# Rotating completion semaphores and a bound of four indirect DMAs in flight, for the logit scatter and the edge-row gathers

A Trainium2 kernel in raw Bass, reviewed for correctness before it was run.

## The reference

~~~python
import numpy as np
import jax
import jax.numpy as jnp
def _softmax(x, axis=-1):
    return jax.nn.softmax(x, axis=axis)
def _gelu(x):
    return jax.nn.gelu(x, approximate=True)
def _silu(x):
    return jax.nn.silu(x)
def _sigmoid(x):
    return jax.nn.sigmoid(x)
def _layernorm(x, axis=-1, eps=1e-05):
    m = jnp.mean(x, axis=axis, keepdims=True)
    v = jnp.var(x, axis=axis, keepdims=True)
    return (x - m) / jnp.sqrt(v + eps)
def _scatter_add(tgt, idx, src, axis=0):
    return tgt.at[idx].add(src)
def _segment_sum(src, seg, n):
    return jax.ops.segment_sum(src, seg, n)
kernel_name = 'mk_gnn_ffn_d1_gnn_r8_624727'
def setup_inputs(seed: int=0):
    np.random.seed(seed)
    _w = jnp.asarray
    def _rec_inputs():
        import jax
        import jax.numpy as jnp
        _gk = jax.random.key(seed)
        x = -0.0003713 + 1 * jax.random.normal(jax.random.fold_in(_gk, 1), (6250, 256), jnp.float32)
        _s = jax.random.randint(jax.random.fold_in(_gk, 2), (100000,), 0, 6250, jnp.int32)
        _d = jax.random.randint(jax.random.fold_in(_gk, 3), (100000,), 0, 6250, jnp.int32)
        _loop = jnp.arange(6250, dtype=jnp.int32)
        src = jnp.concatenate([_s, _d, _loop])
        dst = jnp.concatenate([_d, _s, _loop])
        _o = jnp.argsort(dst, stable=True)
        src = src[_o]
        dst = dst[_o]
        return (x, src, dst)
    x, src, dst = _rec_inputs()
    def _L0_gnn_setup():
        import jax, jax.numpy as jnp
        import numpy as np
        N = 6250
        E = 100000
        IN_DIM = 256
        HID = 64
        HEADS = 4
        NEG_SLOPE = 0.2
        def _gat_forward(x, edge_index, W, att_src, att_dst, bias):
            n = x.shape[0]
            h = (x @ W).reshape(n, HEADS, HID)
            a_src = jnp.einsum('nhf,hf->nh', h, att_src)
            a_dst = jnp.einsum('nhf,hf->nh', h, att_dst)
            loop = jnp.arange(n, dtype=edge_index.dtype)
            src = jnp.concatenate([edge_index[0], loop])
            dst = jnp.concatenate([edge_index[1], loop])
            e = jax.nn.leaky_relu(a_src[src] + a_dst[dst], NEG_SLOPE)
            m = jax.ops.segment_max(e, dst, num_segments=n)
            num = jnp.exp(e - m[dst])
            denom = jax.ops.segment_sum(num, dst, num_segments=n)
            alpha = num / denom[dst]
            msg = alpha[:, :, None] * h[src]
            out = jax.ops.segment_sum(msg, dst, num_segments=n)
            out = out.reshape(n, HEADS * HID) + bias
            return jax.nn.relu(out)
        key = jax.random.key(seed)
        k1, k2, k3, k4, k5, k6 = jax.random.split(key, 6)
        x = jax.random.normal(k1, (N, IN_DIM), dtype=jnp.float32)
        edge_index = jax.random.randint(k2, (2, E), 0, N, dtype=jnp.int64)
        W = jax.random.normal(k3, (IN_DIM, HEADS * HID), dtype=jnp.float32) / np.sqrt(IN_DIM)
        att_src = jax.random.normal(k4, (HEADS, HID), dtype=jnp.float32) / np.sqrt(HID)
        att_dst = jax.random.normal(k5, (HEADS, HID), dtype=jnp.float32) / np.sqrt(HID)
        bias = jnp.zeros((HEADS * HID,), dtype=jnp.float32)
        return {'x': x, 'edge_index': edge_index, 'W': W, 'att_src': att_src, 'att_dst': att_dst, 'bias': bias}
    _L0_gnn_all = _L0_gnn_setup()
    _L0_gnn_in = {k: v for k, v in _L0_gnn_all.items() if k in ('W', 'att_src', 'att_dst', 'bias')}
    del _L0_gnn_all
    def _L0_ffn_setup():
        import jax, jax.numpy as jnp
        import numpy as np
        C = 256
        EPS = 1e-05
        N_ITERS = 30
        def _layernorm(x, w, bias):
            mu = jnp.mean(x, axis=-1, keepdims=True)
            var = jnp.mean(jnp.square(x - mu), axis=-1, keepdims=True)
            return (x - mu) * jax.lax.rsqrt(var + EPS) * w + bias
        key = jax.random.key(seed)
        kx, kw, kb, klw, klb = jax.random.split(key, 5)
        x = jax.random.normal(kx, (8, 256, C), dtype=jnp.float32)
        bound = 1.0 / np.sqrt(C)
        W = jax.random.uniform(kw, (C, C), minval=-bound, maxval=bound, dtype=jnp.float32)
        b = jax.random.uniform(kb, (C,), minval=-bound, maxval=bound, dtype=jnp.float32)
        ln_w = jnp.ones((C,), dtype=jnp.float32)
        ln_b = jnp.zeros((C,), dtype=jnp.float32)
        return {'x': x, 'ln_w': ln_w, 'ln_b': ln_b, 'W': W, 'b': b}
    _L0_ffn_all = _L0_ffn_setup()
    _L0_ffn_in = {k: v for k, v in _L0_ffn_all.items() if k in ('ln_w', 'ln_b', 'W', 'b')}
    del _L0_ffn_all
    return {'x': x, 'src': src, 'dst': dst, 'L0_gnn_W': _L0_gnn_in['W'], 'L0_gnn_att_src': _L0_gnn_in['att_src'], 'L0_gnn_att_dst': _L0_gnn_in['att_dst'], 'L0_gnn_bias': _L0_gnn_in['bias'], 'L0_ffn_ln_w': _L0_ffn_in['ln_w'], 'L0_ffn_ln_b': _L0_ffn_in['ln_b'], 'L0_ffn_W': _L0_ffn_in['W'], 'L0_ffn_b': _L0_ffn_in['b']}
def reference(x, src, dst, L0_gnn_W, L0_gnn_att_src, L0_gnn_att_dst, L0_gnn_bias, L0_ffn_ln_w, L0_ffn_ln_b, L0_ffn_W, L0_ffn_b):
    import jax
    import jax.numpy as jnp
    def _L0_gnn_ref(x, edge_index, W, att_src, att_dst, bias):
        import jax, jax.numpy as jnp
        import numpy as np
        N = 6250
        E = 100000
        IN_DIM = 256
        HID = 64
        HEADS = 4
        NEG_SLOPE = 0.2
        def _gat_forward(x, edge_index, W, att_src, att_dst, bias):
            n = x.shape[0]
            h = (x @ W).reshape(n, HEADS, HID)
            a_src = jnp.einsum('nhf,hf->nh', h, att_src)
            a_dst = jnp.einsum('nhf,hf->nh', h, att_dst)
            loop = jnp.arange(n, dtype=edge_index.dtype)
            src = jnp.concatenate([edge_index[0], loop])
            dst = jnp.concatenate([edge_index[1], loop])
            e = jax.nn.leaky_relu(a_src[src] + a_dst[dst], NEG_SLOPE)
            m = jax.ops.segment_max(e, dst, num_segments=n)
            num = jnp.exp(e - m[dst])
            denom = jax.ops.segment_sum(num, dst, num_segments=n)
            alpha = num / denom[dst]
            msg = alpha[:, :, None] * h[src]
            out = jax.ops.segment_sum(msg, dst, num_segments=n)
            out = out.reshape(n, HEADS * HID) + bias
            return jax.nn.relu(out)
        return _gat_forward(x, edge_index, W, att_src, att_dst, bias)
    def _L0_ffn_ref(x, ln_w, ln_b, W, b):
        import jax, jax.numpy as jnp
        import numpy as np
        C = 256
        EPS = 1e-05
        N_ITERS = 30
        def _layernorm(x, w, bias):
            mu = jnp.mean(x, axis=-1, keepdims=True)
            var = jnp.mean(jnp.square(x - mu), axis=-1, keepdims=True)
            return (x - mu) * jax.lax.rsqrt(var + EPS) * w + bias
        def step(h, _):
            h = h + 0.01 * jnp.tanh(h)
            h = h * jax.nn.sigmoid(h)
            h = _layernorm(h, ln_w, ln_b)
            h = jnp.einsum('bsc,dc->bsd', h, W) + b
            return (h, None)
        x, _ = jax.lax.scan(step, x, None, length=N_ITERS)
        return x
    edge_index = jnp.stack([src, dst])
    x = x + _L0_gnn_ref(_layernorm(x, axis=-1), edge_index, L0_gnn_W, L0_gnn_att_src, L0_gnn_att_dst, L0_gnn_bias)
    x = x + _L0_ffn_ref(_layernorm(x, axis=-1)[None], L0_ffn_ln_w, L0_ffn_ln_b, L0_ffn_W, L0_ffn_b)[0]
    return x
_drawn_inputs = setup_inputs
def setup_inputs(seed=0):
    import zlib
    import numpy as np
    out = dict(_drawn_inputs(seed))
    spreads = {'L0_gnn_bias': (0.0, 0.1), 'L0_ffn_ln_w': (1.0, 0.2), 'L0_ffn_ln_b': (0.0, 0.1)}
    factors = {}
    for name, (base, spread) in spreads.items():
        noise = np.random.default_rng([zlib.crc32(name.encode()), seed]).standard_normal(out[name].shape)
        drawn = base * np.exp(spread * noise) if base else spread * noise
        out[name] = jnp.asarray(drawn.astype(out[name].dtype))
    for name, factor in factors.items():
        out[name] = (out[name] * factor).astype(out[name].dtype)
    return out
~~~

## The kernel before

This version passed the check below.

Parts that the change does not touch are left out, as marked.

~~~python
import concourse.bass as bass
from concourse import mybir
from contextlib import ExitStack
F32 = mybir.dt.float32
I32 = mybir.dt.int32
U32 = mybir.dt.uint32
BF16 = mybir.dt.bfloat16
ALU = mybir.AluOpType
ACT = mybir.ActivationFunctionType
AX = mybir.AxisListType
N, C, H, HID = 6250, 256, 4, 64
E_IN = 206250
P = 128
NT = -(-N // P)
NX = NT + NT % 2
NODES = P * NT
FULL = N // NT
REST = N - FULL * NT
assert FULL == P - 1
HR = HID + 1
SUMS = H * HR
ROW = SUMS + H
T = 13
STEPS = 124
CW = T * STEPS
EPAD = P * CW
E_LAST = E_IN - (P - 1) * CW
assert 0 < E_LAST <= CW
R = 4
TURNS = STEPS // R
assert TURNS * R == STEPS
L = T + 1
SB = 403
NSB = EPAD // SB
assert NSB * SB == EPAD and NSB == 4 * P and CW == 4 * SB
NS = NT + 1
SQ = 10
assert NS % SQ == 0
QT = 7
NQ = NT // QT
assert NQ * QT == NT
NEG = -1.0e30
SLOPE = 0.2
EPS = 1e-5
PAD_DST = 8191
ITERS = 30
CH = 2
NC = NX // CH
U = 5
assert NC % U == 0 and CH == 2
HS = 100.0
class Chain:
    def __init__(self, eng, sem):
        self.eng, self.sem, self.base, self.n, self.reg = eng, sem, 0, 0, 0
    def add(self, ins):
        self.n += 1
        return ins.then_inc(self.sem, 1)
    def mark(self):
        return self.base + self.n
    def wait(self, mark=None):
        self.eng.wait_ge(self.sem, self.reg + (self.mark() if mark is None else mark))
def turns(eng, count, body, chain=None, written=1):
    for i in range(written):
        start = chain.n if chain else 0
        body(i)
    if written == count:
        return
    if chain:
        per = chain.n - start
        chain.base, chain.n = chain.base + chain.n, 0
    with eng.Fori(written, count) as i:
        if chain:
            chain.reg = (i - written) * per
        body(i)
# ... lines 75 to 77 left out
def back(i, u, lag, ring):
    turns_back = (max(lag - u, 0) + ring - 1) // ring
    if isinstance(i, int) and i < turns_back:
        return None
    return i - turns_back, u - lag + turns_back * ring
def schedule(stages, ring):
# ... lines 84 to 96 left out
def part_tiles(b):
    return b * QT, NX if b == NQ - 1 else (b + 1) * QT
def wait_count(eng, sem, count):
    if isinstance(count, int) and count <= 0:
        return
    eng.wait_ge(sem, count)
def node_rows(ap, b):
    t0, t1 = b * QT, (b + 1) * QT
# ... lines 105 to 111 left out
def build(nc, x, src, dst, gW, att_src, att_dst, gbias, ln_w, ln_b, fW, fb, out):
    dram = dict(
        srcp=nc.dram_tensor("srcp", (EPAD,), U32).ap(),
        dstp=nc.dram_tensor("dstp", (NSB, SB), I32).ap(),
        haug=nc.dram_tensor("haug", (NODES, ROW), F32).ap(),
        adn=nc.dram_tensor("adn", (NODES, 2 * H), F32).ap(),
        adz=nc.dram_tensor("adz", (EPAD + NODES, H), F32).ap(),
        sums=nc.dram_tensor("sums", (EPAD + 1, ROW), F32).ap(),
    )
    with ExitStack() as ctx:
        sb = lambda name, shape, dt=F32: ctx.enter_context(nc.sbuf_tensor(name, shape, dt))
        sem = lambda name: ctx.enter_context(nc.semaphore(name))
        res = dict(
            ident=sb("ident", [P, P]),
            ones=sb("ones", [P, P]),
            X=sb("X", [P, NX, C]),
# ... lines 128 to 132 left out
            nmr=sb("nmr", [P, NX]),
            adsum=sb("adsum", [P, NT, 2 * H]),
            eself=sb("eself", [P, NT, H]),
            end_idx=sb("end_idx", [P, NT], U32),
# ... lines 137 to 139 left out
            WT=sb("WT", [P, 2, C]),
            b100=sb("b100", [P, C]),
        )
        with ExitStack() as mid:
            sbm = lambda name, shape, dt=F32: mid.enter_context(nc.sbuf_tensor(name, shape, dt))
# ... lines 145 to 148 left out
def prepare(nc, sem, res, dram, x, src, dst, gW, att_src, att_dst, gbias, ln_w, ln_b, fW, fb):
    ident, ones, X, mv, rstd, nmr, ve = (res[n] for n in ("ident", "ones", "X", "mv", "rstd", "nmr", "ve"))
    bst, half_neg, adsum, eself = (res[n] for n in ("bst", "half_neg", "adsum", "eself"))
    end_idx, e1_idx, maskneg, WT, b100 = (res[n] for n in ("end_idx", "e1_idx", "maskneg", "WT", "b100"))
    KEEP, ZC, AD = res["KEEP"], res["ZC"], res["AD"]
    srcp, dstp, haug, adn, adz, sums = (dram[n] for n in ("srcp", "dstp", "haug", "adn", "adz", "sums"))
    RL = 6
    WID = ROW + 2 * H
    ZR = (EPAD + NODES) // P
    assert ZR * P == EPAD + NODES
    with ExitStack() as ctx:
        sb = lambda name, shape, dt=F32: ctx.enter_context(nc.sbuf_tensor(name, shape, dt))
        pb = lambda name: ctx.enter_context(nc.psum_tensor(name, [P, 512], F32))
        D = sb("D", [P, CW], I32)
# ... lines 163 to 181 left out
        JB = 4
# ... lines 183 to 187 left out
        LR = sb("LR", [P, RL, SB], I32)
# ... lines 189 to 192 left out
        ad0 = sb("ad0", [P, 2 * H])
        W = sb("W", [P, 2, C])
        W2 = sb("W2", [P, 2, WID])
        attb = sb("attb", [P, 2, C])
        wprod = sb("wprod", [P, 2, 2, C])
        gbb = sb("gbb", [P, C])
        brow = sb("brow", [P, ROW])
        fWs = sb("fWs", [P, 2, C])
        fWr = sb("fWr", [P, 2, C])
        lnwb = sb("lnwb", [P, C])
        lnbb = sb("lnbb", [P, C])
        fbc = sb("fbc", [P, 2])
        rowmean = sb("rowmean", [P, 2])
        bcol = sb("bcol", [P, 2])
        bdiag = sb("bdiag", [P, 2, P])
        xn = sb("xn", [P, 2, C])
        xT = sb("xT", [P, 2, 2, P])
        hrow = sb("hrow", [P, 2, QT, ROW])
        ps_xt = [pb(f"ps_xt{i}") for i in range(2)]
        ps_h = [pb(f"ps_h{i}") for i in range(2)]
        ps_wt = [pb(f"ps_wt{i}") for i in range(2)]
        ps_b = pb("ps_b")
        ps_last = pb("ps_last")
        s_in = sem("s_in")
        s_d = sem("s_d")
        s_x = [sem(f"s_x{b}") for b in range(NQ)]
        s_dpad = sem("s_dpad")
        s_pads = sem("s_pads")
        s_zero = sem("s_zero")
        s_xpad = sem("s_xpad")
        s_iota = sem("s_iota")
        s_dstp = sem("s_dstp")
        s_misc = sem("s_misc")
        s_lastd = sem("s_lastd")
        s_lastbc = sem("s_lastbc")
        s_cidx = sem("s_cidx")
        s_lr = [sem(f"s_lr{i}") for i in range(RL)]
        s_cnt1 = sem("s_cnt1")
        s_cnt2 = sem("s_cnt2")
        s_begin = sem("s_begin")
        s_adz0 = sem("s_adz0")
        s_scat = sem("s_scat")
        s_adn = sem("s_adn")
        s_ad0 = sem("s_ad0")
        s_raw = sem("s_raw")
        s_fill = sem("s_fill")
        s_stats = sem("s_stats")
        s_rstd = sem("s_rstd")
        s_xn = sem("s_xn")
        s_xt = sem("s_xt")
        s_xtc = sem("s_xtc")
        s_h = sem("s_h")
        s_hrow = sem("s_hrow")
        s_adsum = sem("s_adsum")
        s_hst = [sem(f"s_hst{i}") for i in range(2)]
        s_wf = sem("s_wf")
        s_wt = sem("s_wt")
        s_dprep = sem("s_dprep")
        s_pprep = sem("s_pprep")
        with nc.Block() as block:
            @block.sync
            def _(sp):
                sp.wait_ge(s_dpad, 1)
                for p0, p1 in ((0, 112), (112, P - 1)):
                    sp.dma_start(D[p0:p1, :], dst[p0 * CW:p1 * CW].rearrange("(p c) -> p c", c=CW)).then_inc(s_d, 16)
                sp.dma_start(D[P - 1:P, 0:E_LAST], dst[(P - 1) * CW:E_IN].rearrange("(a c) -> a c", a=1)).then_inc(s_d, 16)
                sp.wait_ge(s_d, 48)
                sp.dma_start(dstp.rearrange("(p b) c -> p (b c)", p=P), D[:, :]).then_inc(s_dstp, 16)
                sp.wait_ge(s_xpad, 1)
                for b in range(NQ):
                    for p0, p1, t0, t1, rows in node_rows(x, b):
                        sp.dma_start(X[p0:p1, t0:t1, :], rows).then_inc(s_x[b], 16)
                sp.wait_ge(s_zero, 1)
                for q in range(4):
                    sp.dma_start(adz.rearrange("(p c) h -> p (c h)", p=P)[:, q * ZR:(q + 1) * ZR],
                                 raw[:, 0:ZR // 4 + 1, :].rearrange("p c h -> p (c h)")[:, 0:ZR]).then_inc(s_adz0, 16)
                sp.wait_ge(s_pads, 1)
                even = E_IN // P * P
                sp.dma_start(srcp[0:even].rearrange("(p c) -> p c", p=P), src[0:even].rearrange("(p c) -> p c", p=P)).then_inc(s_misc, 16)
                sp.dma_start(srcp[even:E_IN].rearrange("(a c) -> a c", a=1), src[even:E_IN].rearrange("(a c) -> a c", a=1)).then_inc(s_misc, 16)
                sp.dma_start(srcp[E_IN:EPAD].rearrange("(a c) -> a c", a=1), pads[:, :]).then_inc(s_misc, 16)
                sp.dma_start(sums[EPAD:EPAD + 1, :], nullrow[:, :]).then_inc(s_misc, 16)
                for b in range(NQ):
                    sp.wait_ge(s_hrow, (b + 1) * QT)
                    sp.dma_start(haug.rearrange("(p i) c -> p i c", i=NT)[:, b * QT:(b + 1) * QT, :],
                                 hrow[:, b % 2, :, :]).then_inc(s_hst[b % 2], 16)
                sp.wait_ge(s_adsum, NT)
                sp.dma_start(adn.rearrange("(p i) c -> p i c", i=NT), adsum[:, :, :]).then_inc(s_adn, 16)
                sp.wait_ge(s_scat, 16 * NT)
                sp.dma_start(raw[:, :, :], adz[0:EPAD, :].rearrange("(p c) h -> p c h", c=CW)).then_inc(s_raw, 16)
                sp.wait_ge(s_hst[0], 16 * ((NQ + 1) // 2))
                sp.wait_ge(s_hst[1], 16 * (NQ // 2))
                sp.wait_ge(s_misc, 16 * 4)
            @block.scalar
            def _(act):
                act.dma_start(W[:, :, :], gW.rearrange("(k p) n -> p k n", p=P)).then_inc(s_in, 16)
                act.dma_start(attb[:, 0, :], att_src.rearrange("h f -> (h f)").partition_broadcast(P)).then_inc(s_in, 16)
                act.dma_start(attb[:, 1, :], att_dst.rearrange("h f -> (h f)").partition_broadcast(P)).then_inc(s_in, 16)
                act.dma_start(gbb[:, :], gbias.partition_broadcast(P)).then_inc(s_in, 16)
                act.dma_start(fWs[:, :, :], fW.rearrange("(k p) n -> p k n", p=P)).then_inc(s_in, 16)
                act.dma_start(lnwb[:, :], ln_w.partition_broadcast(P)).then_inc(s_in, 16)
                act.dma_start(lnbb[:, :], ln_b.partition_broadcast(P)).then_inc(s_in, 16)
                with nc.allow_non_contiguous_dma(reason="a bias as a column"):
                    act.dma_start(fbc[:, :], fb.rearrange("(k p) -> p k", p=P)).then_inc(s_in, 16)
                def normalise(t):
                    if t >= 2:
                        act.wait_ge(s_xt, t - 1)
                    act.wait_ge(s_rstd, t + 1)
                    nc.scalar.activation(xn[:, t % 2, :], X[:, t, :], ACT.Identity,
                                         scale=rstd[:, t:t + 1], bias=nmr[:, t:t + 1]).then_inc(s_xn, 1)
                def copy_x(t):
                    act.wait_ge(s_xt, t + 1)
                    if t >= 2:
                        act.wait_ge(s_h, t - 1)
                    nc.scalar.activation(xT[:, t % 2, :, :], ps_xt[t % 2][:, 0:C].rearrange("p (k n) -> p k n", k=2),
                                         ACT.Copy).then_inc(s_xtc, 1)
                def copy_logits(t):
                    act.wait_ge(s_hrow, t + 1)
                    nc.scalar.activation(adsum[:, t, :], ps_h[t % 2][:, ROW:WID], ACT.Copy).then_inc(s_adsum, 1)
                for t in range(NT + 2):
                    if t < NT:
                        normalise(t)
                    if 1 <= t < NT + 1:
                        copy_x(t - 1)
                    if t >= 2:
                        copy_logits(t - 2)
            @block.gpsimd
            def _(pool):
                ch = Chain(pool, s_pprep)
                g = nc.gpsimd
# ... lines 323 to 327 left out
                g.memset(ones[:, :], 1.0).then_inc(s_iota, 1)
                g.memset(pads[:, :], 0)
                ch.add(g.memset(nullrow[:, :], 0.0))
                ch.wait()
                g.memset(nullrow[:, SUMS:ROW], NEG).then_inc(s_pads, 1)
                ch.add(g.memset(half_neg[:, :], -0.5))
                def find_rows(q):
                    pool.wait_ge(s_cidx, q + 1)
                    if q == 0:
                        pool.wait_ge(s_dstp, 16)
                    for i in range(q * SQ, (q + 1) * SQ):
                        if i >= RL:
                            pool.wait_ge(s_cnt2, i - RL + 1)
                        pool.indirect_dma_start(out=LR[:, i % RL, :], out_offset=None, in_=dstp[:, :],
                                                in_offset=bass.IndirectOffsetOnAxis(ap=cidx[:, i:i + 1], axis=0),
                                                ).then_inc(s_lr[i % RL], 16)
                def roots(b):
                    t0, t1 = b * QT, (b + 1) * QT
                    pool.wait_ge(s_stats, b + 1)
                    ch.wait()
                    ch.add(g.tensor_tensor(rstd[:, t0:t1], ve[:, t0:t1], half_neg[:, t0:t1], ALU.pow))
                    ch.wait()
                    ch.add(g.tensor_tensor(nmr[:, t0:t1], rstd[:, t0:t1], mv[:, t0:t1, 0], ALU.mult))
                    ch.wait()
                    g.tensor_scalar(nmr[:, t0:t1], nmr[:, t0:t1], -1.0, None, ALU.mult).then_inc(s_rstd, t1 - t0)
                find_rows(0)
                roots(0)
                roots(1)
                find_rows(1)
                roots(2)
                roots(3)
                find_rows(2)
                roots(4)
                roots(5)
                find_rows(3)
                roots(6)
                find_rows(4)
                pool.wait_ge(s_adz0, 16 * 4)
                pool.wait_ge(s_begin, 1)
                for t in range(NT):
                    pool.wait_ge(s_adsum, t + 1)
                    pool.indirect_dma_start(out=adz[:, :], out_offset=bass.IndirectOffsetOnAxis(ap=begin_idx[:, t:t + 1], axis=0),
                                            in_=adsum[:, t, 0:H], in_offset=None).then_inc(s_scat, 16)
                pool.wait_ge(s_adn, 16)
                pool.indirect_dma_start(out=ad0[:, :], out_offset=None, in_=adn[:, :],
                                        in_offset=bass.IndirectOffsetOnAxis(ap=first_idx[:, 0:1], axis=0)).then_inc(s_ad0, 16)
            @block.vector
            def _(dve):
                ch = Chain(dve, s_dprep)
                v = nc.vector
                v.memset(X[96:P, REST:NX, :], 0.0)
                v.memset(X[0:96, NT:NX, :], 0.0).then_inc(s_xpad, 1)
                v.memset(raw[:, 0:ZR // 4 + 1, :], 0.0).then_inc(s_zero, 1)
                ch.add(v.memset(W2[:, :, :], 0.0))
                dve.wait_ge(s_iota, 1)
                v.tensor_copy(iota_k[:, :], iota_i[:, :])
                v.tensor_copy(nid[:, :], nid_i[:, :])
                ch.add(v.tensor_copy(part[:, :], part_i[:, :]))
                ch.wait()
                v.tensor_scalar(ident[:, :], iota_k[:, :], part[:, :], None, ALU.is_equal)
                ch.add(v.tensor_scalar(tri[:, :], iota_k[:, :], part[:, :], None, ALU.is_lt))
                dve.wait_ge(s_d, 48)
                v.tensor_copy(first[:, :], D[:, 0:1])
                ch.add(v.tensor_copy(lasts[:, :], D[:, SB - 1:CW:SB]))
                ch.wait()
                for j in range(4):
                    last = v.tensor_scalar(lastd[:, j, :], ident[:, :], lasts[:, j:j + 1], None, ALU.mult)
                last.then_inc(s_lastd, 1)
                v.tensor_copy(first_idx[:, :], first[:, :])
                dve.wait_ge(s_lastbc, 1)
                def count_blocks(q):
                    for i in range(q * SQ, (q + 1) * SQ):
                        if i >= JB:
                            dve.wait_ge(s_cnt1, i - JB + 1)
                        v.tensor_scalar(junk1[:, i % JB, :], ps_last[:, :], nid[:, i:i + 1], 0.0, ALU.is_lt, ALU.add,
                                        accum_out=cnt1[:, i:i + 1]).then_inc(s_cnt1, 1)
                    dve.wait_ge(s_cnt1, (q + 1) * SQ)
                    v.tensor_copy(cidx[:, q * SQ:(q + 1) * SQ], cnt1[:, q * SQ:(q + 1) * SQ]).then_inc(s_cidx, 1)
                def count_edges(q):
                    for i in range(q * SQ, (q + 1) * SQ):
                        dve.wait_ge(s_lr[i % RL], 16 * (i // RL + 1))
                        if i >= JB:
                            dve.wait_ge(s_cnt2, i - JB + 1)
                        v.tensor_scalar(junk2[:, i % JB, :], LR[:, i % RL, :], nid[:, i:i + 1], 0.0, ALU.is_lt, ALU.add,
                                        accum_out=cnt2[:, i:i + 1]).then_inc(s_cnt2, 1)
                def stats(b):
# ... lines 414 to 422 left out
                    ch.wait()
                    v.tensor_scalar(ve[:, t0:t1], mv[:, t0:t1, 1], EPS, None, ALU.add).then_inc(s_stats, 1)
                def rows(t):
                    b = t // QT
# ... lines 427 to 482 left out
                v.scalar_tensor_tensor(out=where[:, 0, :], in0=begin[:, 0:NT], scalar=-float(EPAD), in1=nid[:, 0:NT],
                                       op0=ALU.add, op1=ALU.subtract)
                ch.add(v.tensor_scalar(where[:, 1, :], begin[:, 1:NS], -float(EPAD + 1), None, ALU.add))
                ch.wait()
                ch.add(v.tensor_tensor(where[:, :, :], where[:, :, :], some[:, :].unsqueeze(1).to_broadcast([P, 2, NT]), ALU.mult))
                ch.wait()
                ch.add(v.scalar_tensor_tensor(out=where[:, 0, :], in0=where[:, 0, :], scalar=float(EPAD), in1=nid[:, 0:NT],
                                              op0=ALU.add, op1=ALU.add))
                v.tensor_scalar(end_idx[:, :], where[:, 1, :], float(EPAD), None, ALU.add)
                ch.wait()
                v.tensor_copy(begin_idx[:, :], where[:, 0, :]).then_inc(s_begin, 1)
# ... lines 494 to 502 left out
                ch.wait()
                v.tensor_scalar(e1_idx[:, :], e1[:, :], -1.0, None, ALU.add)
                ch.add(v.tensor_scalar(meq[:, :], ps_last[:, 3 * P:4 * P], first[:, :], None, ALU.is_equal))
                ch.wait()
                ch.add(v.tensor_tensor(meq[:, :], meq[:, :], tri[:, :], ALU.mult))
                ch.wait()
                v.tensor_scalar(maskneg[:, :], meq[:, :], -1.0, -NEG, ALU.add, ALU.mult)
                dve.wait_ge(s_adsum, NT)
                v.scalar_tensor_tensor(out=eself[:, :, :], in0=adsum[:, :, H:2 * H], scalar=SLOPE, in1=adsum[:, :, H:2 * H],
                                       op0=ALU.mult, op1=ALU.max)
                for k in range(2):
# ... lines 514 to 519 left out
                ch.wait()
                v.tensor_scalar(rowmean[:, :], rowmean[:, :], 1.0 / C, None, ALU.mult)
                ch.add(v.tensor_tensor(bcol[:, :], bcol[:, :], fbc[:, :], ALU.add))
                ch.wait()
                for k in range(2):
                    v.tensor_scalar(fWr[:, k, :], fWr[:, k, :], rowmean[:, k:k + 1], None, ALU.subtract)
                    last = v.tensor_scalar(bdiag[:, k, :], ident[:, :], bcol[:, k:k + 1], HS, ALU.mult, ALU.mult)
                last.then_inc(s_wf, 1)
# ... lines 528 to 550 left out
                def project(t):
                    pe.wait_ge(s_xtc, t + 1)
                    if t >= 2:
                        pe.wait_ge(s_adsum, t - 1)
                    for k in range(2):
                        last = mm(ps_h[t % 2][:, 0:WID], xT[:, t % 2, k, :], W2[:, k, :], start=(k == 0), stop=(k == 1))
                    last.then_inc(s_h, 1)
                pe.wait_ge(s_wf, 1)
                for t in range(NT + 1):
                    if t < NT:
                        transposes(t)
                    if t:
                        project(t - 1)
                pe.wait_ge(s_wf, 2)
                for a in range(2):
                    for k in range(2):
                        nc.tensor.transpose(ps_wt[a][:, k * P:(k + 1) * P], fWr[:, k, a * P:(a + 1) * P], ident[:, :])
                for k in range(2):
                    last = mm(ps_b[:, k * P:(k + 1) * P], ones[:, :], bdiag[:, k, :], start=True, stop=True)
                last.then_inc(s_wt, 1)
def attend(nc, sem, res, dram):
    KEEP, ZC, AD, tail = res["KEEP"], res["ZC"], res["AD"], res["tail"]
    srcp, haug, sums = dram["srcp"], dram["haug"], dram["sums"]
    with ExitStack() as ctx:
        sb = lambda name, shape, dt=F32: ctx.enter_context(nc.sbuf_tensor(name, shape, dt))
        pb = lambda name: ctx.enter_context(nc.psum_tensor(name, [P, 512], F32))
        idx = sb("idx", [P, R, T], U32)
        G = sb("G", [P, R, T, ROW])
        keep = sb("keep", [P, R, T])
        reset = sb("reset", [P, R, H * L + 1])
        z = sb("z", [P, R, H, T])
        lz = sb("lz", [P, R, H * L])
        fw = sb("fw", [P, R, H * L])
        bm = sb("bm", [P, R, H * L])
        el = sb("el", [P, R, H * L])
        decay = sb("decay", [P, R, H])
        carried = sb("carried", [P, 2, SUMS])
        MB = 6
        LEAD = 4
        ps_m = [pb(f"ps_m{i}") for i in range(MB)]
        ps_w = [pb(f"ps_w{i}") for i in range(2)]
        s_g = [sem(f"s_g{u}") for u in range(R)]
        s_idx = [sem(f"s_idx{u}") for u in range(R)]
        s_st = [sem(f"s_st{u}") for u in range(R)]
        s_init = sem("s_init")
        s_keep = sem("s_keep")
        s_el = sem("s_el")
        s_w = sem("s_w")
        s_max = sem("s_max")
        s_carried = sem("s_carried")
        s_sums = sem("s_sums")
        s_datt = sem("s_datt")
        s_tail = sem("s_tail")
        def by_head(ap):
            return ap.rearrange("p (h l) -> p h l", l=L)
        with nc.Block() as block:
            @block.sync
            def _(sp):
                def load_idx(i, u):
                    wait_count(sp, s_g[u], i * (16 * T))
                    sp.nop(nofuse=True)
                    sp.dma_start(idx[:, u, :], srcp.rearrange("(p c) -> p c", c=CW)[:, bass.ds((i * R + u) * T, T)]).then_inc(s_idx[u], 16)
                def store(i, u):
                    k = i * R + u
                    if isinstance(k, int) and k == STEPS - 1:
                        sp.wait_ge(s_max, STEPS)
                        sp.wait_ge(s_sums, STEPS)
                    else:
                        sp.wait_ge(s_carried, k + 2)
                    sp.nop(nofuse=True)
                    sp.dma_start(sums[0:EPAD, :].rearrange("(p c) f -> p c f", c=CW)[:, bass.ds(k * T, T), :],
                                 G[:, u, :, :]).then_inc(s_st[u], 16)
                with nc.allow_non_contiguous_dma(reason="a step's indices of each partition"):
                    stages = [(load_idx, 0), (store, R)]
                    turns(sp, TURNS, schedule(stages, R), written=TURNS)
                    drain(stages, R, STEPS)
                for u in range(R):
                    sp.wait_ge(s_st[u], TURNS * 16)
            @block.gpsimd
            def _(pool):
                def gather(i):
                    for u in range(R):
                        wait_count(pool, s_st[u], i * 16)
                        pool.wait_ge(s_idx[u], (i + 1) * 16)
                        pool.nop(nofuse=True)
                        for t in range(T):
                            pool.indirect_dma_start(
                                out=G[:, u, t, :], out_offset=None, in_=haug[:, :],
                                in_offset=bass.IndirectOffsetOnAxis(ap=idx[:, u, t:t + 1], axis=0),
                            ).then_inc(s_g[u], 16)
                turns(pool, TURNS, gather, written=TURNS)
            @block.scalar
            def _(act):
                def bounds(i, u):
                    k = i * R + u
                    wait_count(act, s_sums, k + 1 - R)
                    act.nop(nofuse=True)
                    nc.scalar.activation(by_head(reset[:, u, 0:H * L])[:, :, 1:L],
                                         ZC[:, bass.ds(k * T, T)].unsqueeze(1).to_broadcast([P, H, T]), ACT.Copy)
                    nc.scalar.activation(keep[:, u, :], KEEP[:, bass.ds(k * T, T)], ACT.Copy).then_inc(s_keep, 1)
                def weights(i, u):
                    act.wait_ge(s_el, i * R + (u + 1))
                    nc.scalar.activation(by_head(lz[:, (u + 1) % R, :])[:, :, 0:1], by_head(bm[:, u, :])[:, :, T:L], ACT.Copy)
                    nc.scalar.activation(ps_w[u % 2][:, 0:H * L], el[:, u, :], ACT.Exp).then_inc(s_w, 1)
                    nc.scalar.activation(decay[:, u, :].unsqueeze(2), by_head(el[:, u, :])[:, :, 0:1], ACT.Exp)
                    nc.scalar.activation(G[:, u, :, SUMS:ROW], by_head(bm[:, u, :])[:, :, 1:L].rearrange("p h t -> p t h"),
                                         ACT.Copy).then_inc(s_max, 1)
                def carry(i, u):
                    k = i * R + u
                    if isinstance(k, int) and k == 0:
                        return
                    act.wait_ge(s_sums, k)
                    act.wait_ge(s_max, k + 1)
                    for h in range(H):
                        last = nc.scalar.activation(carried[:, u % 2, h * HR:(h + 1) * HR], G[:, (u - 1) % R, T - 1, h * HR:(h + 1) * HR],
                                                    ACT.Copy, scale=decay[:, u, h:h + 1])
                    last.then_inc(s_carried, 1)
                act.wait_ge(s_init, 1)
                stages = [(bounds, 0), (weights, 1), (carry, 1)]
                turns(act, TURNS, schedule(stages, R), written=TURNS)
                drain(stages, R, STEPS)
                act.wait_ge(s_sums, STEPS)
                nc.scalar.activation(tail[:, :], G[:, R - 1, T - 1, :], ACT.Copy).then_inc(s_tail, 1)
            @block.vector
            def _(dve):
                ch = Chain(dve, s_datt)
                v = nc.vector
                v.memset(carried[:, 0, :], 0.0).then_inc(s_carried, 1)
                v.memset(reset[:, :, :], NEG)
                v.memset(lz[:, 0, :], NEG).then_inc(s_init, 1)
                dve.wait_ge(s_init, 1)
                def logit_sum(i, u):
                    k = i * R + u
                    dve.wait_ge(s_g[u], (i + 1) * (16 * T))
                    dve.nop(nofuse=True)
                    ch.add(v.tensor_tensor(z[:, u, :, :], G[:, u, :, SUMS:ROW].rearrange("p t h -> p h t"),
                                           AD[:, :, bass.ds(k * T, T)], ALU.add))
                    at["z"] = ch.mark()
                def logit_leaky(i, u):
                    ch.wait(at["z"])
                    ch.add(v.scalar_tensor_tensor(out=by_head(lz[:, u, :])[:, :, 1:L], in0=z[:, u, :, :], scalar=SLOPE,
                                                  in1=z[:, u, :, :], op0=ALU.mult, op1=ALU.max))
                    at["lz"] = ch.mark()
                def max_forward(i, u):
                    k = i * R + u
                    ch.wait(at["lz"])
                    dve.wait_ge(s_keep, k + 1)
                    wait_count(dve, s_w, k)
                    ch.add(v.tensor_tensor_scan(fw[:, u, :], reset[:, u, 0:H * L], lz[:, u, :], NEG, ALU.add, ALU.max))
                    at["fw"] = ch.mark()
                def max_backward(i, u):
                    ch.wait(at["fw"])
                    ch.add(v.tensor_tensor_scan(bm[:, u, :][:, ::-1], reset[:, u, 1:H * L + 1][:, ::-1], fw[:, u, :][:, ::-1],
                                                NEG, ALU.add, ALU.max))
                    at["bm"] = ch.mark()
                def below_max(i, u):
                    ch.wait(at["bm"])
                    v.tensor_tensor(el[:, u, :], lz[:, u, :], bm[:, u, :], ALU.subtract).then_inc(s_el, 1)
                def message(t):
                    def one(i, u):
                        if t == 0:
                            dve.wait_ge(s_w, i * R + (u + 1))
                        elif t == LEAD - 1:
                            wait_count(dve, s_sums, i * R + u)
                        w = by_head(ps_w[u % 2][:, 0:H * L])[:, :, 1 + t:2 + t].to_broadcast([P, H, HR])
                        ch.add(v.tensor_tensor(ps_m[(u * T + t) % MB][:, 0:SUMS].rearrange("p (h f) -> p h f", h=H),
                                               G[:, u, t, 0:SUMS].rearrange("p (h f) -> p h f", h=H), w, ALU.mult))
                        at["m", t] = ch.mark()
                    return one
                def add(t):
                    def one(i, u):
                        k = i * R + u
                        if t == 0:
                            dve.wait_ge(s_carried, k + 1)
                            ch.wait(at["m", 0])
# ... lines 726 to 748 left out
def scan_ffn(nc, sem, res, dram, out):
# ... lines 750 to 753 left out
    with ExitStack() as ctx:
        sb = lambda name, shape, dt=F32: ctx.enter_context(nc.sbuf_tensor(name, shape, dt))
        pb = lambda name: ctx.enter_context(nc.psum_tensor(name, [P, 512], F32))
# ... lines 757 to 768 left out
        S = sb("S", [P, 2, QT, ROW])
# ... lines 770 to 784 left out
        XB = [0, 1, 2, 0, 1]
        XD = [2, 2, 5, 3, 3]
# ... lines 787 to 819 left out
        TURNS_F = NC // U
        ALL = ITERS * NC
        def chunk_rows(ap, j):
            return ap[:, bass.ds(j * CH, CH), :].rearrange("p a c -> p (a c)")
        def iterate(eng, turn):
            turn(0, 0)
            turn(U, U)
            with eng.Fori(2, TURNS_F) as b:
                turn(b * U, b * U)
            with eng.Fori(1, ITERS) as it:
                with eng.Fori(0, TURNS_F) as b:
                    turn(it * NC + b * U, b * U)
        with nc.Block() as block:
# ... lines 833 to 847 left out
            def _(pool):
                ch = Chain(pool, s_pffn)
                g = nc.gpsimd
                pool.indirect_dma_start(out=last_row[:, :], out_offset=None, in_=sums[:, :],
                                        in_offset=bass.IndirectOffsetOnAxis(ap=e1_idx[:, 0:1], axis=0)).then_inc(s_e1, 16)
                pool.wait_ge(s_fixed, 1)
                pool.indirect_dma_start(out=sums[:, :], out_offset=bass.IndirectOffsetOnAxis(ap=e1_idx[:, 0:1], axis=0),
                                        in_=fixed[:, :], in_offset=None).then_inc(s_merged, 16)
                pool.wait_ge(s_merged, 16)
                def ends(b):
                    if b >= 2:
                        pool.wait_ge(s_agg, b - 1)
                    for j in range(QT):
                        t = b * QT + j
                        pool.indirect_dma_start(out=S[:, b % 2, j, :], out_offset=None, in_=sums[:, :],
                                                in_offset=bass.IndirectOffsetOnAxis(ap=end_idx[:, t:t + 1], axis=0),
                                                ).then_inc(s_S[b % 2], 16)
                def roots(b):
# ... lines 866 to 868 left out
                    ch.wait()
                    ch.add(g.tensor_scalar(rstd[:, t0:t1], rstd[:, t0:t1], HS, None, ALU.mult))
                    ch.wait()
                    ch.add(g.tensor_tensor(nmr[:, t0:t1], rstd[:, t0:t1], mv[:, t0:t1, 0], ALU.mult))
                    ch.wait()
                    g.tensor_scalar(nmr[:, t0:t1], nmr[:, t0:t1], -1.0, None, ALU.mult).then_inc(s_x1root, 1)
                for b in range(NQ):
                    ends(b)
# ... lines 877 to 955 left out
            def _(dve):
                ch = Chain(dve, s_dffn)
                v = nc.vector
                for h in range(H):
                    last = v.tensor_scalar(tdiag[:, h, :], ident[:, :], tail[:, SUMS + h:SUMS + h + 1], None, ALU.mult)
                last.then_inc(s_tdiag, 1)
                v.memset(Hs[:, NT:NX, :], 0.0)
# ... lines 963 to 1002 left out
                def tile_heads(ap, width):
                    return ap[:, :, 0:H * width].rearrange("p t (h f) -> p t h f", h=H)[:, :, :, 0:HID]
                def gathered(b):
                    i = b % 2
                    hs = tile_heads(Hs[:, b * QT:(b + 1) * QT, :], HID)
# ... lines 1008 to 1014 left out
                def added(b):
# ... lines 1016 to 1028 left out
                    ch.wait()
                    v.tensor_scalar(ve[:, t0:t1], mv[:, t0:t1, 1], EPS, None, ALU.add).then_inc(s_x1var, 1)
                for b in range(NQ):
                    shares(b)
                    norms(b)
                    if b:
                        added(b - 1)
                    gathered(b)
                added(NQ - 1)
                def stats(q, u):
# ... lines 1039 to 1061 left out
                AHEAD = 3
# ... lines 1063 to 1128 left out
def kernel(x, src, dst, L0_gnn_W, L0_gnn_att_src, L0_gnn_att_dst, L0_gnn_bias,
# ... lines 1130 to 1141 left out
    args = [nc.dram_tensor(n, a.shape, mybir.dt.from_np(a.dtype), kind="ExternalInput").ap() for n, a in arrays.items()]
    out = nc.dram_tensor("out", (N, C), F32, kind="ExternalOutput").ap()
# ... lines 1144 to 1146 left out
~~~

## The change

The change bounds how many indirect DMAs the gpsimd queue keeps in flight, in the scatter of per-node logits into `adz` and in the per-edge gathers from `haug`. Transfers are numbered, dealt round-robin over `FLY = 4` semaphores, and each is issued only after the previous transfer on its semaphore has completed. A semaphore value therefore names exactly which transfers have landed. Consumers that waited on one total now wait on all four semaphores, with counts derived from the transfer number.

~~~diff
--- before.py
+++ after.py
@@ -29,8 +29,9 @@
 R = 4
 TURNS = STEPS // R
 assert TURNS * R == STEPS
 L = T + 1
+FLY = 4
 SB = 403
 NSB = EPAD // SB
 assert NSB * SB == EPAD and NSB == 4 * P and CW == 4 * SB
 NS = NT + 1
@@ -230,9 +231,9 @@
         s_cnt1 = sem("s_cnt1")
         s_cnt2 = sem("s_cnt2")
         s_begin = sem("s_begin")
         s_adz0 = sem("s_adz0")
-        s_scat = sem("s_scat")
+        s_scat = [sem(f"s_scat{q}") for q in range(FLY)]
         s_adn = sem("s_adn")
         s_ad0 = sem("s_ad0")
         s_raw = sem("s_raw")
         s_fill = sem("s_fill")
@@ -277,9 +278,10 @@
                     sp.dma_start(haug.rearrange("(p i) c -> p i c", i=NT)[:, b * QT:(b + 1) * QT, :],
                                  hrow[:, b % 2, :, :]).then_inc(s_hst[b % 2], 16)
                 sp.wait_ge(s_adsum, NT)
                 sp.dma_start(adn.rearrange("(p i) c -> p i c", i=NT), adsum[:, :, :]).then_inc(s_adn, 16)
-                sp.wait_ge(s_scat, 16 * NT)
+                for q in range(FLY):
+                    sp.wait_ge(s_scat[q], 16 * ((NT - q + FLY - 1) // FLY))
                 sp.dma_start(raw[:, :, :], adz[0:EPAD, :].rearrange("(p c) h -> p c h", c=CW)).then_inc(s_raw, 16)
                 sp.wait_ge(s_hst[0], 16 * ((NQ + 1) // 2))
                 sp.wait_ge(s_hst[1], 16 * (NQ // 2))
                 sp.wait_ge(s_misc, 16 * 4)
@@ -365,10 +367,11 @@
                 pool.wait_ge(s_adz0, 16 * 4)
                 pool.wait_ge(s_begin, 1)
                 for t in range(NT):
                     pool.wait_ge(s_adsum, t + 1)
+                    wait_count(pool, s_scat[t % FLY], 16 * (t // FLY))
                     pool.indirect_dma_start(out=adz[:, :], out_offset=bass.IndirectOffsetOnAxis(ap=begin_idx[:, t:t + 1], axis=0),
-                                            in_=adsum[:, t, 0:H], in_offset=None).then_inc(s_scat, 16)
+                                            in_=adsum[:, t, 0:H], in_offset=None).then_inc(s_scat[t % FLY], 16)
                 pool.wait_ge(s_adn, 16)
                 pool.indirect_dma_start(out=ad0[:, :], out_offset=None, in_=adn[:, :],
                                         in_offset=bass.IndirectOffsetOnAxis(ap=first_idx[:, 0:1], axis=0)).then_inc(s_ad0, 16)
             @block.vector
@@ -588,9 +591,9 @@
         MB = 6
         LEAD = 4
         ps_m = [pb(f"ps_m{i}") for i in range(MB)]
         ps_w = [pb(f"ps_w{i}") for i in range(2)]
-        s_g = [sem(f"s_g{u}") for u in range(R)]
+        s_g = [sem(f"s_g{q}") for q in range(FLY)]
         s_idx = [sem(f"s_idx{u}") for u in range(R)]
         s_st = [sem(f"s_st{u}") for u in range(R)]
         s_init = sem("s_init")
         s_keep = sem("s_keep")
@@ -602,13 +605,18 @@
         s_datt = sem("s_datt")
         s_tail = sem("s_tail")
         def by_head(ap):
             return ap.rearrange("p (h l) -> p h l", l=L)
+        def gathered(eng, k):
+            for q in range(FLY):
+                eng.wait_ge(s_g[q], 16 * (((k + 1) * T - q + FLY - 1) // FLY))
         with nc.Block() as block:
             @block.sync
             def _(sp):
                 def load_idx(i, u):
-                    wait_count(sp, s_g[u], i * (16 * T))
+                    k = i * R + u
+                    if k >= R:
+                        gathered(sp, k - R)
                     sp.nop(nofuse=True)
                     sp.dma_start(idx[:, u, :], srcp.rearrange("(p c) -> p c", c=CW)[:, bass.ds((i * R + u) * T, T)]).then_inc(s_idx[u], 16)
                 def store(i, u):
                     k = i * R + u
@@ -633,12 +641,14 @@
                         wait_count(pool, s_st[u], i * 16)
                         pool.wait_ge(s_idx[u], (i + 1) * 16)
                         pool.nop(nofuse=True)
                         for t in range(T):
+                            n = (i * R + u) * T + t
+                            wait_count(pool, s_g[n % FLY], 16 * (n // FLY))
                             pool.indirect_dma_start(
                                 out=G[:, u, t, :], out_offset=None, in_=haug[:, :],
                                 in_offset=bass.IndirectOffsetOnAxis(ap=idx[:, u, t:t + 1], axis=0),
-                            ).then_inc(s_g[u], 16)
+                            ).then_inc(s_g[n % FLY], 16)
                 turns(pool, TURNS, gather, written=TURNS)
             @block.scalar
             def _(act):
                 def bounds(i, u):
@@ -680,9 +690,9 @@
                 v.memset(lz[:, 0, :], NEG).then_inc(s_init, 1)
                 dve.wait_ge(s_init, 1)
                 def logit_sum(i, u):
                     k = i * R + u
-                    dve.wait_ge(s_g[u], (i + 1) * (16 * T))
+                    gathered(dve, k)
                     dve.nop(nofuse=True)
                     ch.add(v.tensor_tensor(z[:, u, :, :], G[:, u, :, SUMS:ROW].rearrange("p t h -> p h t"),
                                            AD[:, :, bass.ds(k * T, T)], ALU.add))
                     at["z"] = ch.mark()
~~~

## The check

The check is the build for the chip, then a run in the instruction-level simulator with its race detector on. The run must end, and the outputs must be finite and agree with the reference within bounds. The ways it can end:

A. it passes
B. a data race: two accesses to the same memory (SBUF, PSUM or DRAM) that nothing orders, a PSUM bank conflict among them
C. a semaphore race: a wait that different increments can meet, or an increment or clear that is not ordered with a wait and can change what the wait sees
D. deadlock or hang: instructions wait on each other for ever, whether the build finds the cycle, the simulator stops, or the run times out
E. NaN or inf turns up in an output or on the way
F. wrong values: finite, but they differ from the reference by more than the check allows
G. a read of memory that was never written or still holds another tile's data, or an access out of bounds
H. the build refuses the kernel: no space, an operand or instruction that the hardware rules do not allow, or a check of the builder such as low-precision accumulation
I. the chip stops the program with an error

## The review, before the run

**Scatter counts.** `NT` is 49. Transfer `t` increments `s_scat[t % FLY]`, so the four semaphores receive 13, 12, 12 and 12 completions. The SP wait `16 * ((NT - q + FLY - 1) // FLY)` evaluates to 52//4, 51//4, 50//4 and 49//4, which are 13, 12, 12 and 12. The read of `adz` into `raw` still follows every scatter.

**Scatter issue.** Before transfer `t`, Pool waits for `16 * (t // FLY)`, the number of earlier transfers on that semaphore. For `t` from 0 to 3 the count is 0 and `wait_count` returns. At `t = 48` it waits for 192, which transfers 0 to 44 of that residue supply. The data wait `s_adsum, t + 1` is kept.

**Gather counts.** `n = k*T + t` runs from 0 to 1611, so each semaphore receives 403 completions and ends at 6448. The old `s_g[u]` reached the same total (31·13·16). `gathered(eng, k)` counts the `n < (k+1)*T` with residue `q`. For `k = 0` this gives 4, 3, 3, 3, which is 13. For `k = 1` it gives 7, 7, 6, 6, which is 26. For `k = 123` each term is 403.

**Semaphore ambiguity.** This is the classic risk when DMAs share a semaphore: the Trainium skill's DMA page warns that early engine increments of a later DMA can fill an earlier count. Here transfer `n` is issued only after `s_g[n % FLY]` reaches `16 * (n // FLY)`, so at most one transfer per semaphore is in flight. A value of 16·m can only come from the first m transfers. The DVE and SP waits use such multiples, so no other set of increments can meet them.

**Reuse of `idx[:, u, :]`.** `load_idx` for step `k` waits `gathered(sp, k - R)`. That covers the last gather reading the slot, and every earlier gather too. It is at least as strong as the old wait. Pool still waits `s_idx[u]` before it reads the new indices.

**Reuse of `G[:, u]`.** Pool still waits `s_st[u]` at `i * 16` before overwriting the slot. `logit_sum` waits all four semaphores before its read. The later readers and writers (`weights`, `message`, `add`, `carry`, `store` and the copy into `tail`) hang off `s_el`, `s_w`, `s_max`, `s_sums`, `s_carried` and the DVE chain `s_datt`, as before.

**Deadlock.** Pool's new waits depend only on DMAs it has already issued. `load_idx(k)` needs gathers up to step `k - R`, and these need stores up to `k - 2R`, which SP issues earlier in its program. No edge points forward. The DVE wait for step `k` needs nothing beyond gathers up to `k`, which Pool issues in order.

**Python values.** `if k >= R` and the list index `s_g[n % FLY]` need plain integers. SP and Pool call `turns(..., written=TURNS)`, so `i` is an integer throughout. A drain with `STEPS = 124` adds no `load_idx`, because its lag is 0.

**End of block.** SP waits every `s_scat` to its final count. DVE's last `gathered` waits all 1612 gathers. No increment is outstanding when the semaphores are released.

**Resources and numerics.** Three more semaphores in `prepare` bring it to well under a hundred of the 256 on the core, of which some are reserved. No SBUF, PSUM, shape, dtype or arithmetic changes, so values and initialisation stand as in the passing version. About 1600 extra waits cost some run time only.

**Least trust.** The DVE driver call in `attend` is among the omitted lines. If its loop were a `Fori`, `((k + 1) * T - q + FLY - 1) // FLY` would act on a register expression and might be refused at build. The three visible engines there are fully written out, so the same is likely for DVE. An omitted use of the old scalar `s_scat`, or of `s_g[u]` with its old meaning, would also break; the visible dependencies give no reason for one.

The change keeps every old ordering edge and adds more.

Chances: A 92%, B 1%, C 2%, D 2%, E 0.5%, F 0.5%, G 0.5%, H 1%, I 0.5%.

Forecast: A.

## The result

The version passed the check. It also gave the right result on a Trainium2 chip.

## An earlier try

An earlier version of this change failed with a semaphore race:

~~~text
SemaphoreRace: Pool (I-789) waits for semaphore $129 s_scat >= 16, which can be met by Pool (I-773) (incremented it to 16) and also by Pool (I-785) (incremented it to 64): on hardware the wait may pass after either.
~~~

From that version to this one:

~~~diff
--- before.py
+++ after.py
@@ -24,19 +24,19 @@
 STEPS = 124
 CW = T * STEPS
 EPAD = P * CW
 E_LAST = E_IN - (P - 1) * CW
 assert 0 < E_LAST <= CW
 R = 4
 TURNS = STEPS // R
 assert TURNS * R == STEPS
 L = T + 1
-IN_FLIGHT = 4
+FLY = 4
 SB = 403
 NSB = EPAD // SB
 assert NSB * SB == EPAD and NSB == 4 * P and CW == 4 * SB
 NS = NT + 1
 SQ = 10
 assert NS % SQ == 0
 QT = 7
 NQ = NT // QT
 assert NQ * QT == NT
@@ -226,19 +226,19 @@
         s_misc = sem("s_misc")
         s_lastd = sem("s_lastd")
         s_lastbc = sem("s_lastbc")
         s_cidx = sem("s_cidx")
         s_lr = [sem(f"s_lr{i}") for i in range(RL)]
         s_cnt1 = sem("s_cnt1")
         s_cnt2 = sem("s_cnt2")
         s_begin = sem("s_begin")
         s_adz0 = sem("s_adz0")
-        s_scat = sem("s_scat")
+        s_scat = [sem(f"s_scat{q}") for q in range(FLY)]
         s_adn = sem("s_adn")
         s_ad0 = sem("s_ad0")
         s_raw = sem("s_raw")
         s_fill = sem("s_fill")
         s_stats = sem("s_stats")
         s_rstd = sem("s_rstd")
         s_xn = sem("s_xn")
         s_xt = sem("s_xt")
         s_xtc = sem("s_xtc")
@@ -273,19 +273,20 @@
                 sp.dma_start(srcp[even:E_IN].rearrange("(a c) -> a c", a=1), src[even:E_IN].rearrange("(a c) -> a c", a=1)).then_inc(s_misc, 16)
                 sp.dma_start(srcp[E_IN:EPAD].rearrange("(a c) -> a c", a=1), pads[:, :]).then_inc(s_misc, 16)
                 sp.dma_start(sums[EPAD:EPAD + 1, :], nullrow[:, :]).then_inc(s_misc, 16)
                 for b in range(NQ):
                     sp.wait_ge(s_hrow, (b + 1) * QT)
                     sp.dma_start(haug.rearrange("(p i) c -> p i c", i=NT)[:, b * QT:(b + 1) * QT, :],
                                  hrow[:, b % 2, :, :]).then_inc(s_hst[b % 2], 16)
                 sp.wait_ge(s_adsum, NT)
                 sp.dma_start(adn.rearrange("(p i) c -> p i c", i=NT), adsum[:, :, :]).then_inc(s_adn, 16)
-                sp.wait_ge(s_scat, 16 * NT)
+                for q in range(FLY):
+                    sp.wait_ge(s_scat[q], 16 * ((NT - q + FLY - 1) // FLY))
                 sp.dma_start(raw[:, :, :], adz[0:EPAD, :].rearrange("(p c) h -> p c h", c=CW)).then_inc(s_raw, 16)
                 sp.wait_ge(s_hst[0], 16 * ((NQ + 1) // 2))
                 sp.wait_ge(s_hst[1], 16 * (NQ // 2))
                 sp.wait_ge(s_misc, 16 * 4)
             @block.scalar
             def _(act):
                 act.dma_start(W[:, :, :], gW.rearrange("(k p) n -> p k n", p=P)).then_inc(s_in, 16)
                 act.dma_start(attb[:, 0, :], att_src.rearrange("h f -> (h f)").partition_broadcast(P)).then_inc(s_in, 16)
                 act.dma_start(attb[:, 1, :], att_dst.rearrange("h f -> (h f)").partition_broadcast(P)).then_inc(s_in, 16)
@@ -361,22 +362,21 @@
                 roots(4)
                 roots(5)
                 find_rows(3)
                 roots(6)
                 find_rows(4)
                 pool.wait_ge(s_adz0, 16 * 4)
                 pool.wait_ge(s_begin, 1)
                 for t in range(NT):
                     pool.wait_ge(s_adsum, t + 1)
-                    if t >= IN_FLIGHT:
-                        pool.wait_ge(s_scat, 16 * (t - IN_FLIGHT + 1))
+                    wait_count(pool, s_scat[t % FLY], 16 * (t // FLY))
                     pool.indirect_dma_start(out=adz[:, :], out_offset=bass.IndirectOffsetOnAxis(ap=begin_idx[:, t:t + 1], axis=0),
-                                            in_=adsum[:, t, 0:H], in_offset=None).then_inc(s_scat, 16)
+                                            in_=adsum[:, t, 0:H], in_offset=None).then_inc(s_scat[t % FLY], 16)
                 pool.wait_ge(s_adn, 16)
                 pool.indirect_dma_start(out=ad0[:, :], out_offset=None, in_=adn[:, :],
                                         in_offset=bass.IndirectOffsetOnAxis(ap=first_idx[:, 0:1], axis=0)).then_inc(s_ad0, 16)
             @block.vector
             def _(dve):
                 ch = Chain(dve, s_dprep)
                 v = nc.vector
                 v.memset(X[96:P, REST:NX, :], 0.0)
                 v.memset(X[0:96, NT:NX, :], 0.0).then_inc(s_xpad, 1)
@@ -586,37 +586,42 @@
         fw = sb("fw", [P, R, H * L])
         bm = sb("bm", [P, R, H * L])
         el = sb("el", [P, R, H * L])
         decay = sb("decay", [P, R, H])
         carried = sb("carried", [P, 2, SUMS])
         MB = 6
         LEAD = 4
         ps_m = [pb(f"ps_m{i}") for i in range(MB)]
         ps_w = [pb(f"ps_w{i}") for i in range(2)]
-        s_g = [sem(f"s_g{u}") for u in range(R)]
+        s_g = [sem(f"s_g{q}") for q in range(FLY)]
         s_idx = [sem(f"s_idx{u}") for u in range(R)]
         s_st = [sem(f"s_st{u}") for u in range(R)]
         s_init = sem("s_init")
         s_keep = sem("s_keep")
         s_el = sem("s_el")
         s_w = sem("s_w")
         s_max = sem("s_max")
         s_carried = sem("s_carried")
         s_sums = sem("s_sums")
         s_datt = sem("s_datt")
         s_tail = sem("s_tail")
         def by_head(ap):
             return ap.rearrange("p (h l) -> p h l", l=L)
+        def gathered(eng, k):
+            for q in range(FLY):
+                eng.wait_ge(s_g[q], 16 * (((k + 1) * T - q + FLY - 1) // FLY))
         with nc.Block() as block:
             @block.sync
             def _(sp):
                 def load_idx(i, u):
-                    wait_count(sp, s_g[u], i * (16 * T))
+                    k = i * R + u
+                    if k >= R:
+                        gathered(sp, k - R)
                     sp.nop(nofuse=True)
                     sp.dma_start(idx[:, u, :], srcp.rearrange("(p c) -> p c", c=CW)[:, bass.ds((i * R + u) * T, T)]).then_inc(s_idx[u], 16)
                 def store(i, u):
                     k = i * R + u
                     if isinstance(k, int) and k == STEPS - 1:
                         sp.wait_ge(s_max, STEPS)
                         sp.wait_ge(s_sums, STEPS)
                     else:
                         sp.wait_ge(s_carried, k + 2)
@@ -625,33 +630,30 @@
                                  G[:, u, :, :]).then_inc(s_st[u], 16)
                 with nc.allow_non_contiguous_dma(reason="a step's indices of each partition"):
                     stages = [(load_idx, 0), (store, R)]
                     turns(sp, TURNS, schedule(stages, R), written=TURNS)
                     drain(stages, R, STEPS)
                 for u in range(R):
                     sp.wait_ge(s_st[u], TURNS * 16)
             @block.gpsimd
             def _(pool):
-                def landed(i, u, t):
-                    k, c = divmod((i * R + u) * T + t - IN_FLIGHT, T)
-                    if k >= 0:
-                        pool.wait_ge(s_g[k % R], (k // R) * (16 * T) + 16 * (c + 1))
                 def gather(i):
                     for u in range(R):
                         wait_count(pool, s_st[u], i * 16)
                         pool.wait_ge(s_idx[u], (i + 1) * 16)
                         pool.nop(nofuse=True)
                         for t in range(T):
-                            landed(i, u, t)
+                            n = (i * R + u) * T + t
+                            wait_count(pool, s_g[n % FLY], 16 * (n // FLY))
                             pool.indirect_dma_start(
                                 out=G[:, u, t, :], out_offset=None, in_=haug[:, :],
                                 in_offset=bass.IndirectOffsetOnAxis(ap=idx[:, u, t:t + 1], axis=0),
-                            ).then_inc(s_g[u], 16)
+                            ).then_inc(s_g[n % FLY], 16)
                 turns(pool, TURNS, gather, written=TURNS)
             @block.scalar
             def _(act):
                 def bounds(i, u):
                     k = i * R + u
                     wait_count(act, s_sums, k + 1 - R)
                     act.nop(nofuse=True)
                     nc.scalar.activation(by_head(reset[:, u, 0:H * L])[:, :, 1:L],
                                          ZC[:, bass.ds(k * T, T)].unsqueeze(1).to_broadcast([P, H, T]), ACT.Copy)
@@ -683,19 +685,19 @@
             def _(dve):
                 ch = Chain(dve, s_datt)
                 v = nc.vector
                 v.memset(carried[:, 0, :], 0.0).then_inc(s_carried, 1)
                 v.memset(reset[:, :, :], NEG)
                 v.memset(lz[:, 0, :], NEG).then_inc(s_init, 1)
                 dve.wait_ge(s_init, 1)
                 def logit_sum(i, u):
                     k = i * R + u
-                    dve.wait_ge(s_g[u], (i + 1) * (16 * T))
+                    gathered(dve, k)
                     dve.nop(nofuse=True)
                     ch.add(v.tensor_tensor(z[:, u, :, :], G[:, u, :, SUMS:ROW].rearrange("p t h -> p h t"),
                                            AD[:, :, bass.ds(k * T, T)], ALU.add))
                     at["z"] = ch.mark()
                 def logit_leaky(i, u):
                     ch.wait(at["z"])
                     ch.add(v.scalar_tensor_tensor(out=by_head(lz[:, u, :])[:, :, 1:L], in0=z[:, u, :, :], scalar=SLOPE,
                                                   in1=z[:, u, :, :], op0=ALU.mult, op1=ALU.max))
                     at["lz"] = ch.mark()
~~~

## Which parts matter

Each of these was run through the same check:

- the change without its part at lines 640 to 684 (from `).then_inc(s_g[u], 16)`) of the kernel before: failed with a semaphore race ("SemaphoreRace: Pool (I-3137) waits for semaphore $151 s_g0 >= 16, which can be met by Pool (I-3125) (incremented it to 16) and also by Pool (I-3134) (incremented it to 64): on hardware the wait may pass after either.")

## Why

**What was at risk.** The change makes Pool wait in the middle of a stream of indirect DMAs. Before it, the waits on these semaphores asked for totals of whole batches. One example is `sp.wait_ge(s_scat, 16 * NT)`, which only all 49 scatters together can reach. A windowed wait asks for an intermediate value instead, so it matters which transfers can produce that value.

**The slip that breaks it.** The earlier try kept one `s_scat` and waited with `pool.wait_ge(s_scat, 16 * (t - IN_FLIGHT + 1))`. The value 16 is asked for at `t = 4`, when transfers 0 to 3 may all be in flight. The detector refused it: the wait "can be met by Pool (I-773) (incremented it to 16) and also by Pool (I-785) (incremented it to 64)". A value of 64 is four increments of 16, so I-785 is the scatter of `t = 3` and I-773 that of `t = 0`. Increments from transfers 1 to 3 could fill the count while transfer 0 was still running. The Trainium skill's page "DMA: Bandwidth & Descriptors" states the same hazard and asks for one semaphore per slot in flight.

**What holds in this version.**
- Transfer `n` increments `s_g[n % FLY]` and is issued only after `wait_count(pool, s_g[n % FLY], 16 * (n // FLY))`.
- The value `16 * (n // FLY)` is the full contribution of every earlier transfer with that residue.
- So at most one transfer per semaphore is in flight, and a multiple of 16 has only one set of increments behind it.
- `s_scat[t % FLY]` follows the same rule.

**Consumers.** `gathered` asks, for each residue `q`, for the number of `n < (k + 1) * T` with that residue. For `k = 0` this is 4, 3, 3, 3, which is 13. For `k = 123` it is 403 each, which is 1612. A later transfer on the semaphore cannot be issued before the asked value is reached. The scatter's final waits are 13, 12, 12 and 12 completions, which is 49.

**Increment and wait must move together.** One run left out the part at lines 640 to 684. The increment stayed at `s_g[u]` and the DVE wait stayed old, while Pool's new wait used `s_g[n % FLY]`. It failed on "s_g0 >= 16". For Pool that is `n = 4`, and gathers 0 to 3 had all gone to `s_g[0]` because `u` is 0 for the whole first step. By counting, `n = 5` would then wait on `s_g[1]`, which no gather issued before it increments. That would be a hang behind the race (not run).

**Buffers.** `load_idx` overwrites `idx[:, u, :]` only after `gathered(sp, k - R)`, which covers the last gathers that read the slot. `G[:, u]` keeps its wait on `s_st[u]`. Pool's new waits look only at transfers Pool issued earlier in code order, so they add no cycle.

**Not settled.** The scatter half was not left out alone on top of this version; only the earlier try bears on it. The DVE driver call is omitted above. The pass shows that the build accepted `gathered(dve, k)`, not whether its loop is written out. No run shows whether a bound of four was needed, or what it costs in time.

## On a chip

The result states that this version gave the right result on a Trainium2 chip, so the usual gap after a simulator pass is closed for that case. What stays open is how the unbounded version before the change behaves on the chip: nothing shown says so. The single-semaphore try was not shown on a chip either, and its hazard there rests on the detector's message and on the skill's DMA page.

## The review in hindsight

The forecast of A was right. The deciding step was "at most one transfer per semaphore is in flight. A value of 16·m can only come from the first m transfers." It is exactly the property that the earlier try lacked and that the run with a part left out destroyed. The review derived it from the issue wait, and it checked the consumer counts with real numbers (4, 3, 3, 3 and 403 each).

It named the omitted DVE driver as the place of least trust and gave a reason to expect plain integers there; the pass bears out that the build accepts it.

One small inaccuracy: "About 1600 extra waits" covers Pool's gather waits alone (1608). With 45 scatter waits, about 360 more on SP and 372 more on DVE, the total is nearer 2400. Nothing about correctness rested on it.

## What to carry to other kernels

When a change adds a bound on DMAs in flight, look at each new wait for an intermediate count and list which transfers can be in flight when it is reached. If more than one of them increments that semaphore, a count short of all of them does not say which has landed. With a window of W, deal the transfers over W semaphores and let each wait for all its predecessors on its own semaphore. Then check that the increment, the issue wait and every consumer's wait use the same numbering, since moving only some of them failed here.
